# A change to a kernel

A Trainium2 kernel in raw Bass. Each change is traced through the code before it is run; then its result is given, and at the end why.

## The inputs

The reference program's inputs, by name, type and shape:

~~~text
x: float32 [12500, 16]
src: int32 [400000]
dst: int32 [400000]
edge_type_8: int32 [400000]
L0_gnn_edge_emb: float32 [8, 256]
L0_gnn_w_ih: float32 [48, 16]
L0_gnn_w_hh: float32 [48, 16]
L0_gnn_b_ih: float32 [48]
L0_gnn_b_hh: float32 [48]
L1_gnn_W1: float32 [64, 32]
L1_gnn_b1: float32 [64]
L1_gnn_W2: float32 [16, 64]
L1_gnn_b2: float32 [16]
~~~

## The kernel

This version passes the check below. Parts that the changes do not touch are left out, as marked.

~~~python
import concourse.bass as bass
from concourse import mybir
from contextlib import ExitStack
f32 = mybir.dt.float32
bf16 = mybir.dt.bfloat16
i32 = mybir.dt.int32
ALU = mybir.AluOpType
ACT = mybir.ActivationFunctionType
AX = mybir.AxisListType
P = 128
N = 12500
E = 400000
D = 16
TYPES = 8
HID = 64
TILES = 25
GROUPS = E // (P * TILES)
CH = 4
CHUNKS = -(-TILES // CH)
LO = 128
# ... lines 21 to 26 stand in the diff
ZC = NJ * (D + 1)
WIN = 128
HALVES = ((0, 3 * CH), (3 * CH, TILES))
def edge_network(nc, x, src, dst, etype, edge_emb, w_ih, w_hh, b_ih, b_hh, W1, b1, W2, b2, out):
    ctx = ExitStack()
    def sb(name, shape, dt):
        return ctx.enter_context(nc.sbuf_tensor(name, shape, dt))
    def sem(name):
        return ctx.enter_context(nc.semaphore(name))
    acc_a = [nc.dram_tensor(f"acc_a{r}", [ROWS, D], f32).ap() for r in range(REPL)]
    acc_b = [nc.dram_tensor(f"acc_b{r}", [ROWS, D], f32).ap() for r in range(REPL)]
    win_a = nc.dram_tensor("win_a", [N, D + 1], f32).ap()
# ... lines 39 to 41 left out
    with ctx:
        banks = [ctx.enter_context(nc.psum_tensor(f"bank{i}", [P, 512], f32)) for i in range(8)]
        identF = sb("identF", [P, P], f32)
        identB = sb("identB", [P, P], bf16)
        iota_i = sb("iota_i", [P, P], i32)
        lane_i = sb("lane_i", [P, 1], i32)
        iotaB = sb("iotaB", [P, P], bf16)
        lane = sb("lane", [P, 1], f32)
# ... lines 50 to 52 left out
        sel_i = sb("sel_i", [4 * TILES, 1], i32)
        sel = sb("sel", [4 * TILES, 2, TILES, P], bf16)
        baseB = sb("baseB", [P, GROUPS + 1], f32)
        baseI = sb("baseI", [1, GROUPS + 2], i32)
# ... lines 57 to 63 stand in the diff
        b1c = sb("b1c", [P, 1], f32)
        W2bd = sb("W2bd", [P, 2 * D], f32)
        b2r = sb("b2r", [P, 2 * D], f32)
        deg = sb("deg", [P, HI], f32)
        dis = sb("dis", [NP, NJ], f32)
        x1 = sb("x1", [NP, NJ * D], f32)
# ... lines 70 to 79 stand in the diff
        def hold(eng, semaphore, value):
            eng.wait_ge(semaphore, value)
            eng.sem_inc(gate, 1)
        s_red, s_tp, s_col, s_row, s_use = (sem("s_" + k) for k in ("red", "tp", "col", "row", "use"))
        zeros = ctx.enter_context(nc.sbuf_tensor("zeros", [P, ZC], f32))
        with nc.sbuf_tensor("ends", [P, 2, GROUPS], f32) as ends, nc.sbuf_tensor("end_col", [GROUPS, 4], f32) as end_col, \
                nc.sbuf_tensor("diag", [GROUPS, 2, GROUPS], f32) as diag, nc.sbuf_tensor("onesF", [GROUPS, P], f32) as onesF, \
                nc.sbuf_tensor("pick", [4 * TILES, 2, 2, TILES], f32) as pick, nc.sbuf_tensor("pick_i", [4 * TILES, TILES], i32) as pick_i, \
                nc.sbuf_tensor("row", [4 * TILES, 1], f32) as row, nc.Block() as block:
            @block.sync
# ... lines 90 to 101 stand in the diff
                sp.dma_start(win_b.rearrange("(p a) w -> p (a w)", p=NP), zeros[0:NP, 0:NJ * D]).then_inc(s_acc, 16)
            @block.scalar
            def _(act):
# ... lines 105 to 129 left out
            @block.gpsimd
            def _(pool):
                nc.gpsimd.iota(iota_i[:, :], pattern=[[1, P]], base=0, channel_multiplier=0)
                nc.gpsimd.iota(lane_i[:, :], pattern=[[1, 1]], base=0, channel_multiplier=1)
# ... lines 134 to 139 stand in the diff
            def _(pe):
                pe.wait_ge(s_red, 1)
                nc.tensor.transpose(banks[0][0:GROUPS, 0:P], ends[:, 0, :], identF[:, :])
                nc.tensor.transpose(banks[0][0:GROUPS, P:2 * P], ends[:, 1, :], identF[:, :]).then_inc(s_tp, 1)
                pe.wait_ge(s_col, 1)
                nc.tensor.matmul(banks[1][:, 0:GROUPS], onesF[:, :], diag[:, 0, :], start=True, stop=True)
                nc.tensor.matmul(banks[1][:, P:P + GROUPS], onesF[:, :], diag[:, 1, :], start=True, stop=True).then_inc(s_row, 1)
            @block.vector
            def _(dve):
# ... lines 149 to 199 left out
        def split3(dve, parts, z, r):
            nc.vector.tensor_copy(parts(0), z)
            dve.drain()
            nc.vector.tensor_tensor(r, z, parts(0), ALU.subtract)
            dve.drain()
            nc.vector.tensor_copy(parts(1), r)
            dve.drain()
            nc.vector.tensor_tensor(r, r, parts(1), ALU.subtract)
            dve.drain()
            return nc.vector.tensor_copy(parts(2), r)
# ... lines 210 to 229 left out
        def group(t, g):
            return t[:, bass.ds(g, 1), :].rearrange("p o j -> p (o j)")
        def prime(pool, accs, scat):
            for r in range(REPL):
                pool.dma_start(accs[r][TRASH:ROWS, :], zeros[:, 0:D]).then_inc(scat[r], 16)
        with ExitStack() as ph:
            def sbA(name, shape, dt):
                return ph.enter_context(nc.sbuf_tensor(name, shape, dt))
# ... lines 238 to 240 left out
            XW = sbA("A_XW", [P, TILES, D], f32)
            xT = sbA("A_xT", [D, 2, 512], f32)
# ... lines 243 to 246 left out
            typf = sbA("A_typf", [P, TILES], f32)
            hif = sbA("A_hif", [P, 2, TILES], f32)
            lof = sbA("A_lof", [P, 2, TILES], f32)
            LOH = sbA("A_LOH", [P, 2, TILES, LO], bf16)
            HIH = sbA("A_HIH", [P, 2, TILES, HI], bf16)
# ... lines 252 to 255 left out
            MK = sbA("A_MK", [P, TILES, TYPES], f32)
            YM = sbA("A_YM", [P, 2, CH, TYPES, D], f32)
            msg = sbA("A_msg", [P, TILES, D], f32)
            res = sbA("A_res", [P, TILES, D], f32)
            MP = sbA("A_MP", [P, 3, TILES, D], bf16)
            MZ = sbA("A_MZ", [P, TILES, D], f32)
            s = {n: sem("A_" + n) for n in (
                "ixs", "gath", "xw", "xt_ps", "xt_sb", "y_ps", "y_use", "parts", "hl", "hlt_ps", "hlt_sb",
# ... lines 264 to 281 stand in the diff
                    hold(pool, s["xw"], g + 1)
                    for j in range(TILES):
                        nc.gpsimd.indirect_dma_start(out=GA[:, j, :], out_offset=None, in_=x, in_offset=bass.IndirectOffsetOnAxis(ap=ixs[:, j:j + 1], axis=0)).then_inc(s["gath"], 16)
                def scatter(pool, g):
                    hold(pool, s["mz"], g + 2)
                    hold(pool, s["ixd"], g + 1)
                    for j in range(TILES):
                        hold(pool, sc[j % REPL], 16 * (1 + PER * g + j // REPL))
                        nc.gpsimd.indirect_dma_start(out=acc_a[j % REPL], out_offset=bass.IndirectOffsetOnAxis(ap=ixd[:, j:j + 1], axis=0), in_=MZ[:, j, :], in_offset=None, compute_op=ALU.add).then_inc(sc[j % REPL], 16)
                def general_pool(pool):
                    pool.wait_ge(s_acc, ACCS)
# ... lines 293 to 298 left out
                    scatter(pool, GROUPS - 2)
                    scatter(pool, GROUPS - 1)
# ... lines 301 to 306 stand in the diff
                    nc.vector.tensor_copy(ixs[:, :], srcI[:, 0, :]).then_inc(s["ixs"], 1)
                    with dve.Fori(0, GROUPS) as g:
                        dve.wait_ge(s["gath"], 16 * TILES * (g + 1))
                        nc.vector.tensor_copy(ixs[:, :], srcI[:, bass.ds(g + 1, 1), :].rearrange("p o j -> p (o j)")).then_inc(s["ixs"], 1)
# ... lines 311 to 328 left out
                            nc.vector.tensor_tensor(HIH[:, k, :, :], iotaB[:, 0:HI].unsqueeze(1).to_broadcast([P, TILES, HI]), hif[:, k, :].unsqueeze(2).to_broadcast([P, TILES, HI]), ALU.is_equal).then_inc(s["onehot"], 1)
# ... lines 330 to 341 left out
                            nc.vector.tensor_tensor(YM[:, c % 2, 0:b - a, :, :], Yp[c % 2][:, 0:P * (b - a)].rearrange("p (j t m) -> p j t m", t=TYPES, m=D), MK[:, a:b, :].unsqueeze(3).to_broadcast([P, b - a, TYPES, D]), ALU.mult).then_inc(s["y_use"], 1)
# ... lines 343 to 347 left out
                        nc.vector.tensor_tensor(deg[:, :], deg[:, :], Hp[:, 0:HI], ALU.add).then_inc(s["deg"], 1)
# ... lines 349 to 376 left out
                def general_pe(pe):
                    pe.sem_inc(s["y_ps"], 2)
                    pe.sem_inc(s["z_ps"], 1)
                    pe.sem_inc(s["hist"], 1)
                    pe.sem_inc(s["xt_done"], 1)
                    with pe.Fori(0, GROUPS) as g:
# ... lines 383 to 416 left out
                        for j in range(TILES):
                            for i in range(3):
                                last = nc.tensor.matmul(Zp[:, D * j:D * (j + 1)], Dm[:, j, :], MP[:, i, j, :], start=(i == 0), stop=(i == 2))
# ... lines 420 to 431 stand in the diff
                        sp.dma_start(win[:, :], win_a[bass.ds(base, WIN), :]).then_inc(f["wload"], 16)
                        sp.wait_ge(f["wnew"], g + 1)
                        sp.dma_start(win_a[bass.ds(base, WIN), :], Rw[:, :]).then_inc(f["wstore"], 16)
                        sp.wait_ge(f["wstore"], 16 * (g + 1))
# ... lines 436 to 448 stand in the diff
                                    nc.scalar.copy(ixs[:, ha:hb], srcI[:, bass.ds(g + 1, 1), ha:hb].rearrange("p o j -> p (o j)")).then_inc(f[f"ixs{h}"], 1)
# ... lines 450 to 481 stand in the diff
                        for j in range(TILES):
                            last = nc.tensor.matmul(Zp[:, 0:3 * (D + 1)], W[:, j, :], MPw[:, j, :, :].rearrange("p i m -> p (i m)"), start=(j == 0), stop=(j == TILES - 1))
                        last.then_inc(f["zw"], 1)
                def window_dve(dve):
# ... lines 486 to 496 stand in the diff
                        nc.vector.tensor_tensor(LOH[:, 0, :, :], iotaB[:, :].unsqueeze(1).to_broadcast([P, TILES, LO]), lof[:, 0, :].unsqueeze(2).to_broadcast([P, TILES, LO]), ALU.is_equal)
                        nc.vector.tensor_tensor(HIH[:, 0, :, :], iotaB[:, 0:HI].unsqueeze(1).to_broadcast([P, TILES, HI]), hif[:, 0, :].unsqueeze(2).to_broadcast([P, TILES, HI]), ALU.is_equal)
                        dve.drain().then_inc(s["onehot"], 1)
                    def places(g):
# ... lines 501 to 513 stand in the diff
                        nc.vector.tensor_tensor(deg[:, :], deg[:, :], Hp[:, 0:HI], ALU.add).then_inc(s["deg"], 1)
                    def sums(g):
                        hold(dve, f["zw"], g + 1)
                        nc.vector.tensor_reduce(Rp[:, :], Zp[:, 0:3 * (D + 1)].rearrange("p (i m) -> p m i", i=3), AX.X, ALU.add).then_inc(f["wread"], 1)
# ... lines 518 to 532 stand in the diff
                        sums(g)
                        places(g + 1)
# ... lines 535 to 537 left out
                def _(pool):
                    spread = flag(pool)
                    with pool.If(spread < 1):
                        window_pool(pool)
                    with pool.Else():
                        general_pool(pool)
                @block.vector
                def _(dve):
                    spread = flag(dve)
                    with dve.If(spread < 1):
                        window_dve(dve)
                    with dve.Else():
                        general_dve(dve)
                @block.scalar
                def _(act):
                    spread = flag(act)
                    with act.If(spread < 1):
                        window_act(act)
                    with act.Else():
                        general_act(act)
                @block.tensor
                def _(pe):
                    spread = flag(pe)
                    with pe.If(spread < 1):
                        window_pe(pe)
                    with pe.Else():
                        general_pe(pe)
                @block.sync
                def _(sp):
                    spread = flag(sp)
                    with sp.If(spread < 1):
                        window_sync(sp)
                    with sp.Else():
                        sp.wait_ge(s_acc, ACCS)
        with ExitStack() as ph:
            def sbN(name, shape, dt):
                return ph.enter_context(nc.sbuf_tensor(name, shape, dt))
# ... lines 575 to 583 left out
            gates = sbN("N_gates", [NP, NJ, 64], f32)
            degT = sbN("N_degT", [HI, LO], f32)
            dg = sbN("N_dg", [NP, NJ], f32)
            mean = sbN("N_mean", [NP, NJ], f32)
# ... lines 588 to 593 stand in the diff
            v3 = lambda t: t[:, :].rearrange("p (j w) -> p j w", w=D)
            with nc.Block() as block:
                @block.sync
                def _(sp):
                    sp.dma_start(wa[:, :, :].rearrange("p j w -> p (j w)"), win_a.rearrange("(p j) w -> p (j w)", p=NP)).then_inc(n_load, 16)
                    sp.dma_start(xn[:, :], x.rearrange("(p j) w -> p (j w)", p=NP)).then_inc(n_load, 16)
# ... lines 600 to 602 left out
                    with sp.Else():
                        for r in range(REPL):
                            sp.dma_start(ms[r][:, :], acc_a[r][0:N, :].rearrange("(p j) w -> p (j w)", p=NP)).then_inc(n_acc, 16)
                        sp.wait_ge(n_acc, 16 * REPL)
                    sp.wait_ge(n_degs, 1)
                    sp.dma_start(deg_d.rearrange("(h l) -> h l", l=LO), degT[:, :]).then_inc(n_degd, 16)
                    sp.wait_ge(n_degd, 16)
                    sp.dma_start(dg[:, :], deg_d[0:N].rearrange("(p j) -> p j", p=NP)).then_inc(n_degd, 16)
# ... lines 611 to 616 stand in the diff
                    nc.scalar.copy(degT[:, :], banks[4][0:HI, 0:LO]).then_inc(n_degs, 1)
                    act.wait_ge(n_mx, 1)
                    act.sem_inc(n_ts, 1)
                    with act.Fori(0, TURNS) as b:
                        nc.scalar.copy(stage[:, :, :].rearrange("p k w -> p (k w)"), mx[:, bass.ds(b * (STEPS * NB), STEPS * NB), :].rearrange("p j w -> p (j w)")).then_inc(n_stage, 1)
                        for k in range(STEPS):
# ... lines 623 to 625 left out
                            nc.scalar.copy(mxT[0:32, k % 2, :], banks[k % 2][0:32, 0:NB * NP]).then_inc(n_ts, 1)
# ... lines 627 to 635 left out
                def _(pe):
# ... lines 637 to 654 left out
                def _(dve):
# ... lines 656 to 696 left out
        with ExitStack() as ph:
            def sbB(name, shape, dt):
                return ph.enter_context(nc.sbuf_tensor(name, shape, dt))
            ixg = sbB("B_ixg", [P, 2, TILES], i32)
            ixz = sbB("B_ixz", [P, 2, TILES], i32)
# ... lines 702 to 723 left out
            ZPt = sbB("B_ZP", [P, 3, 2, TILES, D], bf16)
            ZB = sbB("B_ZB", [P, 2, TILES, D], f32)
# ... lines 726 to 732 stand in the diff
            WT = sbB("B_WT", [WIN, TILES, P], bf16)
            xwin = sbB("B_xwin", [WIN, 2 * D], f32)
# ... lines 735 to 740 left out
            f = {n: sem("B_" + n) for n in ("w", "wt_ps", "wt_sb", "xload", "xp", "xd_ps", "xd", "wload", "wnew", "wstore", "wread", "zw")}
            Tp = [banks[0], banks[1]]
            Hp = [banks[2], banks[3]]
            Vp = [banks[4], banks[5]]
            Bp = banks[6]
# ... lines 746 to 751 left out
            with nc.Block() as block:
                def gather(pool, g):
                    hold(pool, s["ixg"], g + 1)
                    hold(pool, s["cp"], g + 1)
                    for k in range(2):
                        for j in range(TILES):
                            nc.gpsimd.indirect_dma_start(out=GB[:, k, j, :], out_offset=None, in_=table, in_offset=bass.IndirectOffsetOnAxis(ap=ixg[:, k, j:j + 1], axis=0)).then_inc(s[f"gath{k}"], 16)
                def scatter(pool, g):
                    hold(pool, s["zb"], g + 2)
# ... lines 761 to 770 stand in the diff
                        scatter(pool, g)
                        gather(pool, g + 2)
# ... lines 773 to 779 stand in the diff
                        nc.vector.tensor_tensor(PR[:, i, :, :], u, w, ALU.mult)
                    dve.drain()
                    nc.vector.tensor_reduce(dot[:, :, :], PR[:, :, :, :], AX.X, ALU.add)
# ... lines 783 to 809 left out
                def general_dve(dve):
# ... lines 811 to 815 left out
                    with dve.Fori(0, GROUPS) as g:
# ... lines 817 to 847 left out
                        split3(dve, lambda i: ZPt[:, i, :, :, :], zz[:, :, :, :], res[:, :, :, :]).then_inc(s["parts"], 1)
                        nc.vector.tensor_scalar(fm[:, :, :], fm[:, :, :], ramp_col[:, :], None, ALU.is_equal)
                        nc.vector.tensor_scalar(t1[:, :, :], idf[:, :, :], trash_col[:, :], None, ALU.subtract)
                        dve.drain()
# ... lines 852 to 858 stand in the diff
                    act.sem_inc(s["h_sb"], 2)
                    act.sem_inc(s["cp"], 1)
                    act.sem_inc(s["zb"], 1)
                    with act.Fori(0, GROUPS) as g:
# ... lines 863 to 871 left out
                        for c in range(CHUNKS + 1):
                            if c < CHUNKS:
# ... lines 874 to 876 left out
                                nc.scalar.copy(xxT[:, c % 2, 0:P * (b - a)], Tp[c % 2][0:2 * D, 0:P * (b - a)]).then_inc(s["t_sb"], 1)
                            if c > 0:
                                a, b = chunk(c - 1)
                                hold(act, s["h_ps"], 2 + CHUNKS * g + c)
# ... lines 881 to 887 stand in the diff
                        act.drain().then_inc(s["zb"], 1)
                def general_pe(pe):
# ... lines 890 to 892 left out
                    with pe.Fori(0, GROUPS) as g:
                        hold(pe, s["hl"], g + 1)
                        nc.tensor.transpose(HTp, HL[:, :, :].rearrange("p k j -> p (k j)"), identB[:, :]).then_inc(s["hlt_ps"], 1)
# ... lines 896 to 937 left out
                def source_rows(pool, g):
                    hold(pool, s["ixg"], g + 1)
                    hold(pool, s["cp"], g + 1)
                    for j in range(TILES):
                        nc.gpsimd.indirect_dma_start(out=GB[:, 0, j, :], out_offset=None, in_=table, in_offset=bass.IndirectOffsetOnAxis(ap=ixg[:, 0, j:j + 1], axis=0)).then_inc(s["gath0"], 16)
                def source_sums(pool, g):
# ... lines 944 to 953 stand in the diff
                        source_rows(pool, g + 2)
                        source_sums(pool, g)
# ... lines 956 to 962 stand in the diff
                        sp.dma_start(xwin[:, :], table[bass.ds(base, WIN), :]).then_inc(f["xload"], 16)
                    load_rows(0)
                    sp.wait_ge(f["xp"], 1)
                    load_rows(1)
                    with sp.Fori(0, GROUPS) as g:
                        base = sp.value_load(baseI[0:1, bass.ds(g, 1)], min_val=0, max_val=N - WIN)
                        sp.dma_start(win[:, :], win_b[bass.ds(base, WIN), :]).then_inc(f["wload"], 16)
# ... lines 970 to 972 left out
                        sp.wait_ge(f["wnew"], g + 1)
                        sp.dma_start(win_b[bass.ds(base, WIN), :], Rw[:, :]).then_inc(f["wstore"], 16)
                        sp.wait_ge(f["wstore"], 16 * (g + 1))
                        sp.sem_inc(gate, 1)
                    sp.wait_ge(f["xload"], 16 * (GROUPS + 2))
# ... lines 978 to 984 stand in the diff
                        hold(act, s["hlt_ps"], g + 1)
                        nc.scalar.copy(HLT[0:2 * TILES, :], HTw).then_inc(s["hlt_sb"], 1)
                        for r in range(ROUNDS):
                            a, b = WTR * r, min(WTR * r + WTR, TILES)
                            act.wait_ge(f["wt_ps"], ROUNDS * g + r + 1)
                            nc.scalar.copy(WT[:, a:b, :].rearrange("p j e -> p (j e)"), Tp[r % 2][:, :].bitcast(bf16)[:, 0:P * (b - a)]).then_inc(f["wt_sb"], 1)
# ... lines 991 to 1095 left out
                def window_dve(dve):
                    def places(g, q):
                        nc.vector.tensor_scalar(HLi[:, 1, :], group(srcI, g), LO - 1, None, ALU.bitwise_and)
                        nc.vector.tensor_copy(idf[:, q, :], group(srcI, g))
                        nc.vector.tensor_scalar(rel[:, :], group(dstI, g), baseB[:, bass.ds(g, 1)], None, ALU.subtract)
                        dve.drain()
                        nc.vector.tensor_copy(HL[:, 1, :], HLi[:, 1, :])
                        nc.vector.tensor_tensor(HL[:, 0, :], idf[:, q, :], HLi[:, 1, :], ALU.subtract)
                        dve.drain().then_inc(s["hl"], 1)
                        nc.vector.tensor_tensor(W[:, q, :, :], iotaB[:, :].unsqueeze(1).to_broadcast([P, TILES, WIN]), rel[:, :].unsqueeze(2).to_broadcast([P, TILES, WIN]), ALU.is_equal).then_inc(f["w"], 1)
                        hold(dve, f["xload"], 16 * (g + 1))
                        split3(dve, lambda i: xparts[:, i, :], xwin[:, :], xres[:, :]).then_inc(f["xp"], 1)
# ... lines 1108 to 1118 left out
                    def messages(g, q):
# ... lines 1120 to 1124 left out
                        split3(dve, lambda i: Zw[:, :, :, i, :].rearrange("p k j m -> p (k j) m"), zz[:, :, :, :].rearrange("p k j m -> p (k j) m"), res[:, :, :, :].rearrange("p k j m -> p (k j) m")).then_inc(s["parts"], 1)
                        nc.vector.tensor_reduce(fm[:, 0, :], DR[:, :, :], AX.X, ALU.max)
                        dve.drain()
                        nc.vector.tensor_scalar(fm[:, 0, :], fm[:, 0, :], ramp_col[:, :], None, ALU.is_equal)
                        nc.vector.tensor_scalar(t1[:, 0, :], idf[:, q, :], trash_col[:, :], None, ALU.subtract)
                        dve.drain()
# ... lines 1131 to 1137 stand in the diff
                        dve.drain()
                        hold(dve, f["wload"], 16 * (g + 1))
                        nc.vector.tensor_tensor(Rw[:, :], Rp[:, :], win[:, :], ALU.add).then_inc(f["wnew"], 1)
# ... lines 1141 to 1143 left out
                    dve.sem_inc(f["wread"], 1)
# ... lines 1145 to 1158 left out
                def _(pool):
                    spread = flag(pool)
                    with pool.If(spread < 1):
                        window_pool(pool)
                    with pool.Else():
                        general_pool(pool)
                @block.vector
                def _(dve):
                    spread = flag(dve)
                    with dve.If(spread < 1):
                        window_dve(dve)
                    with dve.Else():
                        general_dve(dve)
                @block.scalar
                def _(act):
                    spread = flag(act)
                    with act.If(spread < 1):
                        window_act(act)
                    with act.Else():
                        general_act(act)
                @block.tensor
                def _(pe):
                    spread = flag(pe)
                    with pe.If(spread < 1):
                        window_pe(pe)
                    with pe.Else():
                        general_pe(pe)
                @block.sync
                def _(sp):
                    spread = flag(sp)
                    with sp.If(spread < 1):
                        window_sync(sp)
                    with sp.Else():
                        sp.sem_inc(gate, 1)
        with ExitStack() as ph:
            def sbF(name, shape, dt):
                return ph.enter_context(nc.sbuf_tensor(name, shape, dt))
# ... lines 1196 to 1203 left out
            with nc.Block() as block:
                @block.sync
                def _(sp):
                    for r in range(REPL):
                        sp.dma_start(ms[r][:, :], acc_b[r][0:N, :].rearrange("(p j) w -> p (j w)", p=NP)).then_inc(f_acc[r - 1] if r else f_load, 16)
                    sp.dma_start(wb[:, :], win_b.rearrange("(p j) w -> p (j w)", p=NP)).then_inc(f_acc[REPL - 1], 16)
                    sp.wait_ge(f_y, 1)
                    sp.dma_start(out.rearrange("(p j) w -> p (j w)", p=NP), x1[:, :]).then_inc(f_out, 16)
                    sp.wait_ge(f_out, 16)
                @block.scalar
                def _(act):
                    act.wait_ge(f_var, 1)
                    nc.scalar.activation(var[:, :], var[:, :], ACT.Sqrt).then_inc(f_sd, 1)
                @block.vector
                def _(dve):
# ... lines 1219 to 1251 left out
~~~

## The check

Each version is built for the chip and then run in the instruction-level simulator with its race detector on. The run must end, and the outputs must be finite and agree with the reference within bounds. A version can fail by a data race, a semaphore race, a deadlock, NaN or inf, wrong values, a read of memory that it has not written, or a refusal by the build. The simulator fills memory that was never written with NaN and refuses most reads of bytes that still belong to an earlier tile.

## Change 1, to the kernel above

~~~diff
--- before.py
+++ after.py
@@ -21,6 +21,10 @@
 HI = -(-N // LO)
 NP = 125
 NJ = N // NP
+BIG = 2.0 ** 127
+PE_TILES = 3
+PICKS = 4
+TMASK = -(-TILES // 2)
 TRASH = LO * HI
 ROWS = TRASH + P
 REPL = 5
@@ -57,7 +61,7 @@
         spreadI = sb("spreadI", [1, 1], i32)
         srcI = sb("srcI", [P, GROUPS + 2, TILES], i32)
         dstI = sb("dstI", [P, GROUPS + 2, TILES], i32)
-        typI = sb("typI", [P, GROUPS, TILES], i32)
+        typI = sb("typI", [P, GROUPS + 1, TILES], i32)
         embT = sb("embT", [D, P], f32)
         wg = sb("wg", [34, 64], f32)
         M1 = sb("M1", [2 * D, P], f32)
@@ -70,10 +74,10 @@
         s_load = sem("s_load")
         s_iota = sem("s_iota")
         s_zero = sem("s_zero")
-        s_clear = sem("s_clear")
+        s_type = sem("s_type")
         s_target = sem("s_target")
         s_acc = sem("s_acc")
-        ACCS = 16 * (2 * REPL + 1)
+        ACCS = 16 * (2 * REPL + 2)
         s_wzero = sem("s_wzero")
         s_weights = sem("s_weights")
         gate = sem("gate")
@@ -90,12 +94,11 @@
             def _(sp):
                 sp.dma_start(dstI[:, 0:GROUPS, :], dst.rearrange("(g p j) -> p g j", p=P, j=TILES)).then_inc(s_target, 16)
                 sp.dma_start(srcI[:, 0:GROUPS, :], src.rearrange("(g p j) -> p g j", p=P, j=TILES)).then_inc(s_load, 16)
-                sp.dma_start(typI[:, :, :], etype.rearrange("(g p j) -> p g j", p=P, j=TILES)).then_inc(s_load, 16)
+                sp.wait_ge(s_target, 16)
+                sp.wait_ge(s_load, 16)
+                sp.dma_start(typI[:, 0:GROUPS, :], etype.rearrange("(g p j) -> p g j", p=P, j=TILES)).then_inc(s_type, 16)
                 sp.wait_ge(s_zero, 1)
-                sp.dma_start(win_a.rearrange("(p a) w -> p (a w)", p=NP), zeros[0:NP, 0:NJ * (D + 1)]).then_inc(s_clear, 16)
-                sp.wait_ge(s_target, 16)
-                sp.wait_ge(s_load, 32)
-                sp.wait_ge(s_clear, 16)
+                sp.dma_start(win_a.rearrange("(p a) w -> p (a w)", p=NP), zeros[0:NP, 0:NJ * (D + 1)]).then_inc(s_acc, 16)
                 for r in range(REPL):
                     for acc in (acc_a[r], acc_b[r]):
                         sp.dma_start(acc[0:TRASH, :].rearrange("(p a) w -> p (a w)", p=P), zeros[:, 0:TRASH * D // P]).then_inc(s_acc, 16)
@@ -134,6 +137,7 @@
                 nc.gpsimd.iota(sel_i[:, :], pattern=[[1, 1]], base=0, channel_multiplier=1)
                 nc.gpsimd.iota(pick_i[:, :], pattern=[[1, TILES]], base=0, channel_multiplier=0)
                 nc.gpsimd.memset(srcI[:, GROUPS:GROUPS + 2, :], 0)
+                nc.gpsimd.memset(typI[:, GROUPS:GROUPS + 1, :], 0)
                 nc.gpsimd.memset(baseI[:, :], 0)
                 nc.gpsimd.memset(dstI[:, GROUPS:GROUPS + 2, :], 0).then_inc(s_iota, 1)
             @block.tensor
@@ -264,18 +268,38 @@
                 "b_ps", "d_sb", "z_ps", "mz", "ixd", "onehot", "hist", "deg", "xt_done")}
             sc = [sem(f"A_scat{r}") for r in range(REPL)]
             PER = TILES // REPL
+            PICKED = range(TILES - PE_TILES, TILES)
+            WHALVES = (HALVES[0], (HALVES[1][0], TILES - PE_TILES))
+            XF = sbA("A_XF", [LO, HI, D], f32)
+            XR = sbA("A_XR", [LO, HI, D], f32)
+            XP = sbA("A_XP", [LO, 3, HI, D], bf16)
+            hi_small = sbA("A_hi_small", [HI, HI], f32)
+            hi_mask = sbA("A_hi_mask", [HI, HI, D], bf16)
+            tt = TYPES * TMASK
+            ty_eq = sbA("A_ty_eq", [tt, TMASK, TYPES], f32)
+            ty_own = sbA("A_ty_own", [tt, TMASK], f32)
+            ty_mask = sbA("A_ty_mask", [tt, TMASK, TYPES, D], bf16)
+            TYH = sbA("A_TYH", [P, 2, TMASK, TYPES], bf16)
+            TYT = sbA("A_TYT", [tt, 2, P], bf16)
+            LOT = sbA("A_LOT", [LO, PE_TILES, P], bf16)
+            HIT = sbA("A_HIT", [HI, PE_TILES, P], bf16)
+            best = sbA("A_best", [P, PE_TILES, PICKS, D], f32)
             W = sbA("A_W", [P, TILES, WIN], bf16)
             MPw = sbA("A_MPw", [P, TILES, 3, D + 1], bf16)
             rel = sbA("A_rel", [P, TILES], f32)
             Rp = sbA("A_Rp", [WIN, D + 1], f32)
             Rw = sbA("A_Rw", [WIN, D + 1], f32)
             win = sbA("A_win", [WIN, D + 1], f32)
-            f = {n: sem("A_" + n) for n in ("ixs0", "ixs1", "gath0", "gath1", "xw0", "xw1", "w", "wload", "wnew", "wstore", "wread", "zw")}
+            f = {n: sem("A_" + n) for n in ("xclear", "xtab", "tab", "ty", "ty_ps", "ty_sb", "lh_ps", "lh_sb", "pick_ps", "pick_use", "picked", "ixs0", "ixs1", "gath0", "gath1", "xw0", "xw1", "w", "wload", "wnew", "wstore", "wread", "zw")}
             Tp = [banks[0], banks[1]]
             Yp = [banks[2], banks[3]]
             Bp = [banks[4], banks[5]]
             Zp, Hp = banks[6], banks[7]
             HTp = Hp[0:4 * TILES, 256:320].bitcast(bf16)
+            HSTEP = -(-HI // PICKS)
+            PICK_AT = 1
+            TYp = Zp[:, 256:256 + P].bitcast(bf16)
+            LHp = Hp[:, P:P + PE_TILES * P].bitcast(bf16)
             with nc.Block() as block:
                 def gather(pool, g):
                     hold(pool, s["ixs"], g + 1)
@@ -301,6 +325,7 @@
                     for r in range(REPL):
                         pool.wait_ge(sc[r], 16 * (1 + PER * GROUPS))
                 def general_dve(dve):
+                    dve.wait_ge(s_type, 16)
                     dve.sem_inc(s["y_use"], 2)
                     dve.sem_inc(s["d_sb"], 2)
                     dve.sem_inc(s["deg"], 1)
@@ -420,12 +445,17 @@
                         last.then_inc(s["z_ps"], 1)
                 def window_pool(pool):
                     with pool.Fori(0, GROUPS) as g:
-                        for h, (a, b) in enumerate(HALVES):
+                        for h, (a, b) in enumerate(WHALVES):
                             hold(pool, f[f"ixs{h}"], g + 1)
                             hold(pool, f[f"xw{h}"], g + 1)
                             for j in range(a, b):
                                 nc.gpsimd.indirect_dma_start(out=GA[:, j, :], out_offset=None, in_=x, in_offset=bass.IndirectOffsetOnAxis(ap=ixs[:, j:j + 1], axis=0)).then_inc(f[f"gath{h}"], 16)
                 def window_sync(sp):
+                    full = LO * (HI - 1)
+                    sp.wait_ge(f["xclear"], 1)
+                    with nc.allow_non_contiguous_dma(reason="rows of nodes to their partitions"):
+                        sp.dma_start(XF[:, 0:HI - 1, :], x[0:full, :].rearrange("(h l) w -> l h w", l=LO)).then_inc(f["xtab"], 16)
+                        sp.dma_start(XF[0:N - full, HI - 1, :], x[full:N, :]).then_inc(f["xtab"], 16)
                     sp.wait_ge(s_acc, ACCS)
                     with sp.Fori(0, GROUPS) as g:
                         base = sp.value_load(baseI[0:1, bass.ds(g, 1)], min_val=0, max_val=N - WIN)
@@ -436,13 +466,15 @@
                         sp.sem_inc(gate, 1)
                 def window_act(act):
                     act.sem_inc(s["xt_sb"], 2)
-                    for h, (a, b) in enumerate(HALVES):
+                    for h, (a, b) in enumerate(WHALVES):
                         nc.scalar.copy(ixs[:, a:b], srcI[:, 0, a:b]).then_inc(f[f"ixs{h}"], 1)
                         act.sem_inc(f[f"xw{h}"], 1)
+                    act.wait_ge(f["ty_ps"], 1)
+                    nc.scalar.copy(TYT[:, :, :].rearrange("p k e -> p (k e)"), TYp[0:tt, :]).then_inc(f["ty_sb"], 1)
                     with act.Fori(0, GROUPS) as g:
                         for c in range(CHUNKS):
                             a, b = chunk(c)
-                            for h, (ha, hb) in enumerate(HALVES):
+                            for h, (ha, hb) in enumerate(WHALVES):
                                 if a == ha:
                                     act.wait_ge(f[f"gath{h}"], 16 * (hb - ha) * (g + 1))
                                     nc.scalar.copy(XW[:, ha:hb, :], GA[:, ha:hb, :]).then_inc(f[f"xw{h}"], 1)
@@ -450,32 +482,70 @@
                             hold(act, s["y_ps"], CHUNKS * g + c + 1)
                             act.wait_ge(s["xt_ps"], CHUNKS * g + c + 1)
                             nc.scalar.copy(xT[:, c % 2, 0:P * (b - a)], Tp[c % 2][0:D, 0:P * (b - a)]).then_inc(s["xt_sb"], 1)
+                            if c == PICK_AT:
+                                act.wait_ge(f["lh_ps"], g + 1)
+                                nc.scalar.copy(LOT[:, :, :].rearrange("p k e -> p (k e)"), LHp[:, 0:PE_TILES * P])
+                                nc.scalar.copy(HIT[:, :, :].rearrange("p k e -> p (k e)"), LHp[0:HI, PE_TILES * P:2 * PE_TILES * P])
+                                act.drain().then_inc(f["lh_sb"], 1)
+                        act.wait_ge(f["ty_ps"], g + 2)
+                        nc.scalar.copy(TYT[:, :, :].rearrange("p k e -> p (k e)"), TYp[0:tt, :]).then_inc(f["ty_sb"], 1)
                 def window_pe(pe):
+                    def types(g):
+                        hold(pe, f["ty"], g + 1)
+                        for k in range(2):
+                            last = nc.tensor.transpose(TYp[0:tt, P * k:P * (k + 1)], TYH[:, k, :, :].rearrange("p j t -> p (j t)"), identB[:, :])
+                        last.then_inc(f["ty_ps"], 1)
+                    def counts(g):
+                        hold(pe, s["onehot"], g + 1)
+                        hold(pe, s["deg"], g + 1)
+                        for j in range(TILES):
+                            last = nc.tensor.matmul(Hp[:, 0:HI], LOH[:, 0, j, :], HIH[:, 0, j, :], start=(j == 0), stop=(j == TILES - 1))
+                        last.then_inc(s["hist"], 1)
+                        for k, j in enumerate(PICKED):
+                            nc.tensor.transpose(LHp[:, P * k:P * (k + 1)], LOH[:, 0, j, :], identB[:, :])
+                            last = nc.tensor.transpose(LHp[0:HI, P * (PE_TILES + k):P * (PE_TILES + k + 1)], HIH[:, 0, j, :], identB[:, :])
+                        last.then_inc(f["lh_ps"], 1)
+                    def pick(g, k):
+                        hold(pe, f["lh_sb"], g + 1)
+                        for r in range(PICKS):
+                            a, b = HSTEP * r, min(HSTEP * r + HSTEP, HI)
+                            hold(pe, f["pick_use"], PICKS * PE_TILES * g + PICKS * k + r + 1)
+                            out = Bp[r % 2][:, 0:D * (b - a)]
+                            for i in range(3):
+                                nc.tensor.matmul(out, LOT[:, k, :], XP[:, i, a:b, :].rearrange("p h w -> p (h w)"), start=(i == 0), stop=False)
+                            nc.tensor.matmul(out, HIT[:, k, :], hi_mask[:, a:b, :].rearrange("p h w -> p (h w)"), start=False, stop=True).then_inc(f["pick_ps"], 1)
                     pe.sem_inc(s["y_ps"], 2)
+                    hold(pe, f["tab"], 1)
+                    types(0)
                     with pe.Fori(0, GROUPS) as g:
                         for c in range(CHUNKS + 1):
                             if c < CHUNKS:
                                 a, b = chunk(c)
-                                for h, (ha, hb) in enumerate(HALVES):
+                                for h, (ha, hb) in enumerate(WHALVES):
                                     if a == ha:
                                         hold(pe, f[f"xw{h}"], g + 2)
                                 hold(pe, s["xt_sb"], CHUNKS * g + c + 1)
                                 for j in range(a, b):
+                                    if j in PICKED:
+                                        hold(pe, f["picked"], PE_TILES * g + j - PICKED[0] + 1)
                                     last = nc.tensor.transpose(Tp[c % 2][0:D, P * (j - a):P * (j - a + 1)], XW[:, j, :], identF[:, :])
                                 last.then_inc(s["xt_ps"], 1)
                             if c > 0:
                                 a, b = chunk(c - 1)
                                 hold(pe, s["xt_sb"], 2 + CHUNKS * g + c)
                                 hold(pe, s["y_use"], CHUNKS * g + c)
+                                if c == 1:
+                                    hold(pe, f["ty_sb"], g + 1)
                                 for j in range(a, b):
-                                    last = nc.tensor.matmul(Yp[(c - 1) % 2][:, P * (j - a):P * (j - a + 1)], xT[:, (c - 1) % 2, P * (j - a):P * (j - a + 1)], embT[:, :], start=True, stop=True)
+                                    out = Yp[(c - 1) % 2][:, P * (j - a):P * (j - a + 1)]
+                                    nc.tensor.matmul(out, xT[:, (c - 1) % 2, P * (j - a):P * (j - a + 1)], embT[:, :], start=True, stop=False)
+                                    last = nc.tensor.matmul(out, TYT[:, j // TMASK, :], ty_mask[:, j % TMASK, :, :].rearrange("p t m -> p (t m)"), start=False, stop=True)
                                 last.then_inc(s["y_ps"], 1)
-                            if c == 2:
-                                hold(pe, s["onehot"], g + 1)
-                                hold(pe, s["deg"], g + 1)
-                                for j in range(TILES):
-                                    last = nc.tensor.matmul(Hp[:, 0:HI], LOH[:, 0, j, :], HIH[:, 0, j, :], start=(j == 0), stop=(j == TILES - 1))
-                                last.then_inc(s["hist"], 1)
+                            if c == PICK_AT:
+                                counts(g)
+                            if PICK_AT < c <= PICK_AT + PE_TILES:
+                                pick(g, c - PICK_AT - 1)
+                        types(g + 1)
                         hold(pe, s["parts"], g + 1)
                         hold(pe, f["w"], g + 1)
                         hold(pe, f["wread"], g + 1)
@@ -486,11 +556,9 @@
                     def counts(g):
                         nc.vector.tensor_scalar(HLi[:, 1, :], group(srcI, g), LO - 1, None, ALU.bitwise_and)
                         nc.vector.tensor_copy(idf[:, 0, :], group(srcI, g))
-                        nc.vector.tensor_copy(typf[:, :], group(typI, g))
                         dve.drain()
                         nc.vector.tensor_copy(lof[:, 0, :], HLi[:, 1, :])
                         nc.vector.tensor_tensor(hif[:, 0, :], idf[:, 0, :], HLi[:, 1, :], ALU.subtract)
-                        nc.vector.tensor_tensor(MK[:, :, :], iotaB[:, 0:TYPES].unsqueeze(1).to_broadcast([P, TILES, TYPES]), typf[:, :].unsqueeze(2).to_broadcast([P, TILES, TYPES]), ALU.is_equal)
                         dve.drain()
                         nc.vector.tensor_scalar(hif[:, 0, :], hif[:, 0, :], 1.0 / LO, None, ALU.mult)
                         dve.drain()
@@ -501,13 +569,28 @@
                         nc.vector.tensor_scalar(rel[:, :], group(dstI, g), baseB[:, bass.ds(g, 1)], None, ALU.subtract)
                         dve.drain()
                         nc.vector.tensor_tensor(W[:, :, :], iotaB[:, :].unsqueeze(1).to_broadcast([P, TILES, WIN]), rel[:, :].unsqueeze(2).to_broadcast([P, TILES, WIN]), ALU.is_equal).then_inc(f["w"], 1)
+                    def types(g):
+                        nc.vector.tensor_copy(typf[:, :], group(typI, g))
+                        dve.drain()
+                        for k in range(2):
+                            a, b = TMASK * k, min(TMASK * k + TMASK, TILES)
+                            last = nc.vector.tensor_tensor(TYH[:, k, 0:b - a, :], iotaB[:, 0:TYPES].unsqueeze(1).to_broadcast([P, b - a, TYPES]), typf[:, a:b].unsqueeze(2).to_broadcast([P, b - a, TYPES]), ALU.is_equal)
+                        dve.drain().then_inc(f["ty"], 1)
                     def messages(g):
+                        hold(dve, f["ty_ps"], g + 1)
+                        types(g + 1)
                         for c in range(CHUNKS):
                             a, b = chunk(c)
                             dve.wait_ge(s["y_ps"], 2 + CHUNKS * g + c + 1)
-                            nc.vector.tensor_tensor(YM[:, c % 2, 0:b - a, :, :], Yp[c % 2][:, 0:P * (b - a)].rearrange("p (j t m) -> p j t m", t=TYPES, m=D), MK[:, a:b, :].unsqueeze(3).to_broadcast([P, b - a, TYPES, D]), ALU.mult).then_inc(s["y_use"], 1)
-                            dve.drain()
-                            nc.vector.tensor_reduce(msg[:, a:b, :], YM[:, c % 2, 0:b - a, :, :].rearrange("p j t m -> p j m t"), AX.X, ALU.add)
+                            nc.vector.tensor_reduce(msg[:, a:b, :], Yp[c % 2][:, 0:P * (b - a)].rearrange("p (j t m) -> p j m t", t=TYPES, m=D), AX.X, ALU.max).then_inc(s["y_use"], 1)
+                            if PICK_AT <= c < PICK_AT + PE_TILES:
+                                k = c - PICK_AT
+                                for r in range(PICKS):
+                                    n = min(HSTEP, HI - HSTEP * r)
+                                    dve.wait_ge(f["pick_ps"], PICKS * PE_TILES * g + PICKS * k + r + 1)
+                                    nc.vector.tensor_reduce(best[:, k, r, :], Bp[r % 2][:, 0:D * n].rearrange("p (h w) -> p w h", w=D), AX.X, ALU.max).then_inc(f["pick_use"], 1)
+                                dve.drain()
+                                nc.vector.tensor_reduce(XW[:, PICKED[k], :], best[:, k, :, :].rearrange("p r w -> p w r"), AX.X, ALU.max).then_inc(f["picked"], 1)
                         dve.drain()
                         split3(dve, lambda i: MPw[:, :, i, 0:D], msg[:, :, :], res[:, :, :]).then_inc(s["parts"], 1)
                         hold(dve, s["hist"], g + 1)
@@ -518,15 +601,33 @@
                         dve.drain()
                         hold(dve, f["wload"], 16 * (g + 1))
                         nc.vector.tensor_tensor(Rw[:, :], Rp[:, :], win[:, :], ALU.add).then_inc(f["wnew"], 1)
+                    nc.vector.memset(XF[:, HI - 1, :], 0.0).then_inc(f["xclear"], 1)
+                    nc.vector.memset(TYH[:, :, :, :], 0.0)
+                    nc.vector.tensor_scalar(hi_small[:, :], iotaB[0:HI, 0:HI], lane[0:HI, :], BIG, ALU.is_equal, ALU.mult)
+                    nc.vector.tensor_scalar(ty_eq[:, :, :].rearrange("p j t -> p (j t)"), iotaB[0:tt, 0:tt], lane[0:tt, :], BIG, ALU.is_equal, ALU.mult)
+                    dve.drain()
+                    nc.vector.tensor_scalar(hi_small[:, :], hi_small[:, :], -BIG, None, ALU.add)
+                    nc.vector.tensor_reduce(ty_own[:, :], ty_eq[:, :, :], AX.X, ALU.max)
+                    dve.drain()
+                    nc.vector.tensor_copy(hi_mask[:, :, :], hi_small[:, :].unsqueeze(2).to_broadcast([HI, HI, D]))
+                    nc.vector.tensor_tensor(ty_eq[:, :, :], ty_eq[:, :, :], ty_own[:, :].unsqueeze(2).to_broadcast([tt, TMASK, TYPES]), ALU.subtract)
+                    dve.drain()
+                    nc.vector.tensor_copy(ty_mask[:, :, :, :].rearrange("p j t m -> p (j t) m"), ty_eq[:, :, :].rearrange("p j t -> p (j t)").unsqueeze(2).to_broadcast([tt, tt, D]))
+                    dve.wait_ge(s_type, 16)
+                    types(0)
+                    counts(0)
+                    places(0)
+                    dve.wait_ge(f["xtab"], 32)
+                    split3(dve, lambda i: XP[:, i, :, :], XF[:, :, :], XR[:, :, :])
+                    dve.drain().then_inc(f["tab"], 1)
                     dve.sem_inc(s["y_use"], 2)
+                    dve.sem_inc(f["pick_use"], 2)
                     dve.sem_inc(s["deg"], 1)
                     dve.sem_inc(f["wread"], 1)
                     nc.vector.memset(MPw[:, :, :, :], 0.0)
                     dve.drain()
                     nc.vector.memset(MPw[:, :, 0, D:D + 1], 1.0)
                     dve.drain()
-                    counts(0)
-                    places(0)
                     with dve.Fori(0, GROUPS - 1) as g:
                         messages(g)
                         counts(g + 1)
@@ -588,6 +689,7 @@
             var = sbN("N_var", [NP, NJ], f32)
             sq = sbN("N_sq", [NP, NJ, D], f32)
             tab = sbN("N_tab", [NP, NJ, 2 * D], f32)
+            scB = [sem(f"B_scat{r}") for r in range(REPL)]
             n_load, n_acc, n_ones, n_degp, n_degs, n_degd = (sem("N_" + k) for k in ("load", "acc", "ones", "degp", "degs", "degd"))
             n_mx, n_stage, n_tp, n_ts, n_gp, n_gs = (sem("N_" + k) for k in ("mx", "stage", "tp", "ts", "gp", "gs"))
             n_rz, n_ng, n_n, n_var, n_sd, n_dg, n_ds, n_tab, n_out = (sem("N_" + k) for k in ("rz", "ng", "n", "var", "sd", "dg", "ds", "tab", "out"))
@@ -611,6 +713,9 @@
                     sp.wait_ge(n_tab, 1)
                     sp.dma_start(table.rearrange("(p j) w -> p (j w)", p=NP), tab[:, :, :].rearrange("p j w -> p (j w)")).then_inc(n_out, 16)
                     sp.wait_ge(n_out, 16)
+                @block.gpsimd
+                def _(pool):
+                    prime(pool, acc_b, scB)
                 @block.scalar
                 def _(act):
                     act.wait_ge(n_degp, 1)
@@ -726,7 +831,6 @@
             s = {n: sem("B_" + n) for n in (
                 "ixg", "gath0", "gath1", "cp", "t_ps", "t_sb", "h_ps", "h_sb", "v_ps", "v_use", "parts", "hl", "hlt_ps",
                 "hlt_sb", "b_ps", "d_sb", "z_ps", "zb", "ixz", "work", "hfree")}
-            sc = [sem(f"B_scat{r}") for r in range(REPL)]
             PER = 2 * TILES // REPL
             W = sbB("B_W", [P, 2, TILES, WIN], bf16)
             XTw = sbB("B_XTw", [P, 2, 2, TILES, D], f32)
@@ -761,10 +865,9 @@
                     hold(pool, s["ixz"], g + 1)
                     for q in range(2 * TILES):
                         k, j, r = q // TILES, q % TILES, q % REPL
-                        hold(pool, sc[r], 16 * (1 + PER * g + q // REPL))
-                        nc.gpsimd.indirect_dma_start(out=acc_b[r], out_offset=bass.IndirectOffsetOnAxis(ap=ixz[:, k, j:j + 1], axis=0), in_=ZB[:, k, j, :], in_offset=None, compute_op=ALU.add).then_inc(sc[r], 16)
+                        hold(pool, scB[r], 16 * (1 + PER * g + q // REPL))
+                        nc.gpsimd.indirect_dma_start(out=acc_b[r], out_offset=bass.IndirectOffsetOnAxis(ap=ixz[:, k, j:j + 1], axis=0), in_=ZB[:, k, j, :], in_offset=None, compute_op=ALU.add).then_inc(scB[r], 16)
                 def general_pool(pool):
-                    prime(pool, acc_b, sc)
                     gather(pool, 0)
                     gather(pool, 1)
                     with pool.Fori(0, GROUPS - 2) as g:
@@ -773,7 +876,7 @@
                     scatter(pool, GROUPS - 2)
                     scatter(pool, GROUPS - 1)
                     for r in range(REPL):
-                        pool.wait_ge(sc[r], 16 * (1 + PER * GROUPS))
+                        pool.wait_ge(scB[r], 16 * (1 + PER * GROUPS))
                 def diffuse(dve, xs, xd):
                     A, B = AB[:, :, 0, :], AB[:, :, 1, :]
                     for i, (u, w) in enumerate(((A, A), (B, B), (A, xd), (B, xd), (A, xs), (B, xs), (A, B))):
@@ -852,7 +955,7 @@
                         nc.vector.tensor_tensor(t1[:, :, :], t1[:, :, :], fm[:, :, :], ALU.mult)
                         dve.drain()
                         for r in range(REPL):
-                            hold(dve, sc[r], 16 * (1 + PER * g))
+                            hold(dve, scB[r], 16 * (1 + PER * g))
                         nc.vector.tensor_scalar(ixz[:, :, :], t1[:, :, :], trash_col[:, :], None, ALU.add).then_inc(s["ixz"], 1)
                 def general_act(act):
                     act.sem_inc(s["t_sb"], 2)
@@ -881,7 +984,7 @@
                                 hold(act, s["hfree"], CHUNKS * g + c)
                                 nc.scalar.activation(Hs[:, (c - 1) % 2, 0:P * (b - a)], Hp[(c - 1) % 2][:, 0:P * (b - a)], ACT.Relu, bias=b1c[:, :]).then_inc(s["h_sb"], 1)
                         for r in range(REPL):
-                            hold(act, sc[r], 16 * (1 + PER * g))
+                            hold(act, scB[r], 16 * (1 + PER * g))
                         hold(act, s["z_ps"], g + 2)
                         for k in range(2):
                             nc.scalar.copy(ZB[:, k, :, :].rearrange("p j m -> p (j m)"), bank_z[k][:, 0:TILES * D])
@@ -944,10 +1047,9 @@
                     hold(pool, s["zb"], g + 2)
                     hold(pool, s["ixz"], g + 1)
                     for j in range(TILES):
-                        hold(pool, sc[j % REPL], 16 * (1 + TILES // REPL * g + j // REPL))
-                        nc.gpsimd.indirect_dma_start(out=acc_b[j % REPL], out_offset=bass.IndirectOffsetOnAxis(ap=ixz[:, 0, j:j + 1], axis=0), in_=ZB[:, 0, j, :], in_offset=None, compute_op=ALU.add).then_inc(sc[j % REPL], 16)
+                        hold(pool, scB[j % REPL], 16 * (1 + TILES // REPL * g + j // REPL))
+                        nc.gpsimd.indirect_dma_start(out=acc_b[j % REPL], out_offset=bass.IndirectOffsetOnAxis(ap=ixz[:, 0, j:j + 1], axis=0), in_=ZB[:, 0, j, :], in_offset=None, compute_op=ALU.add).then_inc(scB[j % REPL], 16)
                 def window_pool(pool):
-                    prime(pool, acc_b, sc)
                     source_rows(pool, 0)
                     source_rows(pool, 1)
                     with pool.Fori(0, GROUPS - 2) as g:
@@ -956,7 +1058,7 @@
                     source_sums(pool, GROUPS - 2)
                     source_sums(pool, GROUPS - 1)
                     for r in range(REPL):
-                        pool.wait_ge(sc[r], 16 * (1 + TILES // REPL * GROUPS))
+                        pool.wait_ge(scB[r], 16 * (1 + TILES // REPL * GROUPS))
                 def window_sync(sp):
                     def load_rows(g):
                         base = sp.value_load(baseI[0:1, bass.ds(g, 1)], min_val=0, max_val=N - WIN)
@@ -978,7 +1080,7 @@
                 def window_act(act):
                     def group_sums(g):
                         for r in range(REPL):
-                            hold(act, sc[r], 16 * (1 + TILES // REPL * g))
+                            hold(act, scB[r], 16 * (1 + TILES // REPL * g))
                         act.wait_ge(s["z_ps"], g + 1)
                         nc.scalar.copy(ZB[:, 0, :, :].rearrange("p j m -> p (j m)"), BpW[0][:, 0:TILES * D]).then_inc(s["zb"], 1)
                     def vectors(g, q, sums_of=None):
@@ -1131,7 +1233,7 @@
                         nc.vector.tensor_tensor(t1[:, 0, :], t1[:, 0, :], fm[:, 0, :], ALU.mult)
                         dve.drain()
                         for r in range(REPL):
-                            hold(dve, sc[r], 16 * (1 + TILES // REPL * g))
+                            hold(dve, scB[r], 16 * (1 + TILES // REPL * g))
                         nc.vector.tensor_scalar(ixz[:, 0, :], t1[:, 0, :], trash_col[:, :], None, ALU.add).then_inc(s["ixz"], 1)
                         hold(dve, f["zw"], g + 1)
                         nc.vector.tensor_reduce(Rp[:, :], BpW[1][:, 0:3 * D].rearrange("p (i m) -> p m i", i=3), AX.X, ALU.add).then_inc(f["wread"], 1)
~~~

### Trace

1. Hunks in order.
- Constants BIG, PE_TILES=3, PICKS=4, TMASK=13. HI=98, GROUPS=125, CHUNKS=7.
- typI grows to GROUPS+1 groups. s_clear goes, s_type comes, and ACCS = 16*12.
- The first sync block moves the type load and the win_a clear; gpsimd clears typI's last group.
- Phase A adds XF, XR, XP, masks, TYH, TYT, LOT, HIT, best, eleven semaphores, TYp in bank 6 and LHp in bank 7.
- general_dve waits on s_type.
- window_pool and window_act use WHALVES (0..12, 12..22). window_sync loads XF.
- window_act copies LOT, HIT and TYT. window_pe adds types, counts, pick and mask matmuls.
- window_dve replaces the MK multiply by max reductions, adds types and builds the masks.
- B_scat semaphores become scB, primed in the N block.

2. Do the start-up counts agree? s_acc now gets win_a, win_b and 2*5 accumulators, twelve DMAs, 192 = ACCS. The load of types is awaited by `dve.wait_ge(s_type, 16)` in both paths before typI is read. `zeros` is opened outside the inner `with`, so its bytes outlive the DMAs.

3. Is XF fully written? full = 128*97 = 12416, so N-full = 84. DVE clears `XF[:, HI - 1, :]`, sync waits xclear 1, two DMAs add 32, and DVE waits 32 before split3. Columns 0..96 come from the first DMA, column 97 from the memset and then the second. The two DMAs write disjoint bytes. Every read byte has a writer.

4. Space: XF 6272, XR 6272, XP 9408, hi_mask 3136, ty_mask 3328 and roughly 4 KB of the rest give about 32 KB per partition. The total cannot be formed from the printed lines. The visible large tensors (three index tables at about 12.7 KB, sel 12.8 KB, LOH 12.8 KB, HIH 9.8 KB) suggest no pressure.

5. Is the pick arithmetic right? hi_small is BIG on the diagonal, then BIG-BIG = 0 there and -BIG elsewhere. 2^127 is exact in bf16. Three XP parts accumulate first, then the mask; the right column keeps x, others sit near -BIG. Blocks are 25,25,25,23 columns: 400 fp32 at most, inside a bank. Max over blocks returns x, finite.

6. Type mask: row q = (j,t). For its own j, ty_eq minus ty_own is 0 at its t and -BIG at the others; for foreign j it is 0-0. So only j % 13 acts. Tiles 13..24 use slots 0..11 of k=1; slot 12 was zeroed by the memset. Both matmul operands have 104 partitions. Max over t then gives the chosen product, with no cancellation.

7. Pick banks 4 and 5: pick_use starts at 2, and use i needs i+1, so write i follows the read of i-2. `pick_ps` gates each read. At g=0, k=0, r=2 the need is 3, one reduction done. For g=124, k=2, r=3 the need is 12*124+12 = 1500 with 2+1498 given. Consistent.

8. Deadlock? PE c=1 makes lh_ps; ACT, after its chunk 1 copy, makes lh_sb; PE c=2 writes y chunk 1 and then pick 0, while DVE at c=1 reads in that order. Picks 1 and 2 follow at PE c=3 and 4. Chunk 5's transposes need picked 3g+1 and 3g+2, chunk 6 needs 3g+3, all produced by DVE c=1..3 from y chunks already issued. For types, DVE gives ty g+2 in messages(g) after ty_ps g+1; PE asks for g+2 at its end. The last trip uses `typI` group 125, cleared. No cycle.

9. Buffer reuse. TYH is rewritten after ty_ps g+1. TYT is rewritten after ty_ps g+2, which follows all chunk matmuls of g on PE; the PSUM page of the Trainium skill says MATMULs start and complete in program order. LOH is rewritten by DVE counts(g+1) after pick_ps, later on PE than the LOH transposes. XW tiles 22..24 are rewritten after pick_ps of the next group, again past the old transposes. All closed.

10. Bank 7: counts writes columns 0..97, then transposes fill 128..511. hist fires before those transposes; can DVE's deg read meet them? DVE has by then waited for pick_ps, which needs lh_sb, and so both the transposes and ACT's reads. The next counts holds deg g+2. Ordered for the whole bank.

11. Bank 6: TYp is `Zp[:, 256:256 + P]`, the window sums are `Zp[:, 0:3 * (D + 1)]`, columns 0..50. PE types(g+1) against DVE sums(g-1): DVE's ty g+2 comes from a drain after that read, so it closes.

12. Next pair in bank 6: ACT, at the end of trip g, waits ty_ps g+2 and reads `TYp[0:tt, :]`, partitions 0..103. PE, right after `types(g + 1)`, holds parts g+1, w g+1 and wread g+1, then writes Zp on partitions 0..127. Does any of these imply ACT's read? parts g+1 comes from DVE after y_ps, picks and split3, none of which waits on ty_sb g+2. w g+1 comes from places(g), wread g+1 from sums(g-1). The PE wait on ty_sb g+2 is only at c == 1 of trip g+1, after these matmuls. At g=0: ty_sb 2 is awaited in trip 1, while the Zp matmuls of trip 0 need only parts 1, w 1, wread 1. Nothing orders ACT's read against PE's write.

13. Columns differ, but the PSUM page states that a different address in one bank and quadrant still collides, any pairing of two engines. DVE's sums(g) read of bank 6 is also unordered with the ACT read. In time, ACT copies 256 columns while DVE still has a reduction and split3 before parts, so an actual overlap is unlikely; an ordering-based check would still see it.

14. Phase B: scB is primed in the N block by gpsimd, each adding 16, matching `16 * (1 + ...)`. The prime writes rows from TRASH up, disjoint from the clears. Other N-block lines are left out.

15. Weighing: values, counts and progress hold. The one fault is step 12's unordered ACT read and PE write of bank 6. It is missing on every trip, though the usual timing keeps the accesses apart. The forecast is a PSUM bank conflict reported as a data race, with a pass possible if only bytes or actual overlap are compared.

Verdict before the run: it fails with a data race (chance of passing: 44 in 100).

### Result

The version failed with a data race.

~~~text
PsumBankConflict: PSUM bank conflict (core 0): PE WRITE(bank6) and the earlier Activation READ(bank6) both use PSUM bank 6, partitions 0-31, and nothing orders them: the earlier instruction is Activation instruction #34 and engine PE is only synchronized with Activation instructions through #33.
Prior Instruction I-1496 : ACT TensorCopy wait:S[A_ty_ps]>=R[Activation_tmp_1493] out=[dt.bfloat16@A_TYT_set:[[256, 104], [1, 256]]] in=[dt.bfloat16@bank6_set+512:[[1024, 104], [1, 256]]]  update:S[A_ty_sb]++1
Current Instruction I-1920 :  PE Matmult out=[dt.float32@bank6_set:[[512, 128], [1, 51]]] in=[dt.bfloat16@A_MPw_set:[[1275, 128], [1, 51]], dt.bfloat16@A_W_set:[[3200, 128], [1, 128]]] start_tensor_calc=True stop_tensor_calc=False tile_size=(128, 128) tile_position=(0, 0) 
~~~

## Trying a fix

Step 12 found this. Prior I-1496 is the ACT copy of `TYp` out of bank6 into `TYT`; current I-1920 is the PE window matmul into `Zp`, synchronized only through Activation instruction #33, not #34. `types(g + 1)` must be followed by a wait for `ty_sb` at g + 2 before those matmuls, which also orders the read in `sums(g)`.

~~~diff
--- before.py
+++ after.py
@@ -547,4 +547,5 @@
                                 pick(g, c - PICK_AT - 1)
                         types(g + 1)
+                        hold(pe, f["ty_sb"], g + 2)
                         hold(pe, s["parts"], g + 1)
                         hold(pe, f["w"], g + 1)
~~~

ACT gives `ty_sb` one increment before its loop and one per trip, so g + 2 is exactly the copy that follows `types(g + 1)`, and the last need, 126, is met. That copy waits only for `ty_ps`, already issued by PE, so no cycle arises. DVE's `sums(g)` follows through `zw`. The remaining risk is a second fault in later trips or in left-out lines, hidden by the first stop; banks 4, 5 and 7 recount as ordered. Chance of passing: 82 in 100.

The patched version passed the check.

The pass confirms that the added hold orders ACT's read before the `Zp` matmuls, though the patched version was not run on a chip. It cures the fault, and PE's work after `types(g + 1)` now waits for that copy. The forecast's "waits only for `ty_ps`" describes the copy's own wait: on ACT it also follows the trip's earlier waits, such as `act.wait_ge(f["lh_ps"], g + 1)`. The hold at `c == 1` now matters only in trip 0.

## Why change 1 failed

The rule that decides the case comes from the PSUM page of the Trainium skill and from the message: two engines need an order per bank and quadrant, so disjoint columns do not help. Before the change, the printed window lines of phase A kept only PE and DVE in bank 6, and `zw` and `wread` ordered those two.

On a chip, simultaneous accesses would raise `PSUM_COLLISION` and could spoil the read. Nothing in the code excludes that, though timing makes it uncommon (not run).

The trace in hindsight. Step 12 decided it, and its pair is the one in the message. Step 15 is too narrow where it calls that pair the one fault: step 13's second pair, ACT's read beside DVE's `sums(g)` read of bank 6, was unordered too. The patched version orders it, because `zw` now follows the `ty_sb` hold. The result settles step 15's doubt: the check objects to missing order on a bank, with different columns and no need for actual overlap. How often the accesses would overlap in time stays a guess. Step 4's space total and step 14's view of the N block rested partly on left-out lines.

To carry over. When a new PSUM view shares a bank with an existing accumulator, check that any two accesses by different engines to the same bank and quadrant are ordered, reads against reads included. Here PE's next write there had to come after ACT's read of the view; a wait placed only before the next use of the copied data came too late.
